# Where the register-addressed sender-row tiles fall in the unit sequence, and their sharing of the `wide` slots with the last group's one-hots

A Trainium2 kernel in Tile, reviewed for correctness before it was run.

## The reference

~~~python
import numpy as np
import jax
import jax.numpy as jnp
def _softmax(x, axis=-1):
    return jax.nn.softmax(x, axis=axis)
def _gelu(x):
    return jax.nn.gelu(x, approximate=True)
def _silu(x):
    return jax.nn.silu(x)
def _sigmoid(x):
    return jax.nn.sigmoid(x)
def _layernorm(x, axis=-1, eps=1e-05):
    m = jnp.mean(x, axis=axis, keepdims=True)
    v = jnp.var(x, axis=axis, keepdims=True)
    return (x - m) / jnp.sqrt(v + eps)
def _scatter_add(tgt, idx, src, axis=0):
    return tgt.at[idx].add(src)
def _segment_sum(src, seg, n):
    return jax.ops.segment_sum(src, seg, n)
kernel_name = 'mk_gnn_resnorm_d1_gnn_r8_5393a1'
def setup_inputs(seed: int=0):
    np.random.seed(seed)
    _w = jnp.asarray
    def _rec_inputs():
        import jax
        import jax.numpy as jnp
        _gk = jax.random.key(seed)
        x = -0.000202 + 1 * jax.random.normal(jax.random.fold_in(_gk, 1), (6250, 128), jnp.float32)
        _s = jax.random.randint(jax.random.fold_in(_gk, 2), (100000,), 0, 6250, jnp.int32)
        _d = jax.random.randint(jax.random.fold_in(_gk, 3), (100000,), 0, 6250, jnp.int32)
        _loop = jnp.arange(6250, dtype=jnp.int32)
        src = jnp.concatenate([_s, _d, _loop])
        dst = jnp.concatenate([_d, _s, _loop])
        _o = jnp.argsort(dst, stable=True)
        src = src[_o]
        dst = dst[_o]
        edge_attr_32 = 0.000196303 + 1.00016 * jax.random.normal(jax.random.fold_in(_gk, 12), (206250, 32), jnp.float32)
        edge_attr_32_n2 = 0.000196303 + 1.00016 * jax.random.normal(jax.random.fold_in(_gk, 13), (206250, 32), jnp.float32)
        edge_weight = jax.random.uniform(jax.random.fold_in(_gk, 14), (206250,), jnp.float32, 0.0, 0.999999)
        return (x, src, dst, edge_attr_32, edge_attr_32_n2, edge_weight)
    x, src, dst, edge_attr_32, edge_attr_32_n2, edge_weight = _rec_inputs()
    def _L0_gnn_setup():
        import jax, jax.numpy as jnp
        import numpy as np
        N_NODES = 6250
        N_EDGES = 100000
        D = 128
        D_RAD = 32
        D_SPH = 32
        NUM_HEADS = 8
        HEAD_DIM = D // NUM_HEADS
        AVG_NUM_NEIGHBORS = 16.0
        key = jax.random.key(seed)
        ks = jax.random.split(key, 17)
        s = lambda fan_in: 1.0 / np.sqrt(fan_in)
        return {'node_feats': jax.random.normal(ks[0], (N_NODES, D), jnp.float32), 'edge_feats': jax.random.normal(ks[1], (N_EDGES, D_RAD), jnp.float32), 'chi_scalar': jax.random.normal(ks[2], (N_EDGES, D_SPH), jnp.float32), 'cutoffs': jax.random.uniform(ks[3], (N_EDGES,), jnp.float32), 'senders': jax.random.randint(ks[4], (N_EDGES,), 0, N_NODES, jnp.int32), 'receivers': jax.random.randint(ks[5], (N_EDGES,), 0, N_NODES, jnp.int32), 'rad_W1': jax.random.normal(ks[6], (D_RAD, D), jnp.float32) * s(D_RAD), 'rad_b1': jnp.zeros((D,), jnp.float32), 'rad_W2': jax.random.normal(ks[7], (D, D), jnp.float32) * s(D), 'rad_b2': jnp.zeros((D,), jnp.float32), 'sph_W1': jax.random.normal(ks[8], (D_SPH, D), jnp.float32) * s(D_SPH), 'sph_b1': jnp.zeros((D,), jnp.float32), 'sph_W2': jax.random.normal(ks[9], (D, D), jnp.float32) * s(D), 'sph_b2': jnp.zeros((D,), jnp.float32), 'Wq': jax.random.normal(ks[10], (D, D), jnp.float32) * s(D), 'Wk': jax.random.normal(ks[11], (D, D), jnp.float32) * s(D), 'Wv': jax.random.normal(ks[12], (D, D), jnp.float32) * s(D)}
    _L0_gnn_all = _L0_gnn_setup()
    _L0_gnn_in = {k: v for k, v in _L0_gnn_all.items() if k in ('rad_W1', 'rad_b1', 'rad_W2', 'rad_b2', 'sph_W1', 'sph_b1', 'sph_W2', 'sph_b2', 'Wq', 'Wk', 'Wv')}
    del _L0_gnn_all
    return {'x': x, 'src': src, 'dst': dst, 'edge_attr_32': edge_attr_32, 'edge_attr_32_n2': edge_attr_32_n2, 'edge_weight': edge_weight, 'L0_gnn_rad_W1': _L0_gnn_in['rad_W1'], 'L0_gnn_rad_b1': _L0_gnn_in['rad_b1'], 'L0_gnn_rad_W2': _L0_gnn_in['rad_W2'], 'L0_gnn_rad_b2': _L0_gnn_in['rad_b2'], 'L0_gnn_sph_W1': _L0_gnn_in['sph_W1'], 'L0_gnn_sph_b1': _L0_gnn_in['sph_b1'], 'L0_gnn_sph_W2': _L0_gnn_in['sph_W2'], 'L0_gnn_sph_b2': _L0_gnn_in['sph_b2'], 'L0_gnn_Wq': _L0_gnn_in['Wq'], 'L0_gnn_Wk': _L0_gnn_in['Wk'], 'L0_gnn_Wv': _L0_gnn_in['Wv']}
def reference(x, src, dst, edge_attr_32, edge_attr_32_n2, edge_weight, L0_gnn_rad_W1, L0_gnn_rad_b1, L0_gnn_rad_W2, L0_gnn_rad_b2, L0_gnn_sph_W1, L0_gnn_sph_b1, L0_gnn_sph_W2, L0_gnn_sph_b2, L0_gnn_Wq, L0_gnn_Wk, L0_gnn_Wv):
    import jax
    import jax.numpy as jnp
    def _L0_gnn_ref(node_feats, edge_feats, chi_scalar, cutoffs, senders, receivers, rad_W1, rad_b1, rad_W2, rad_b2, sph_W1, sph_b1, sph_W2, sph_b2, Wq, Wk, Wv):
        import jax, jax.numpy as jnp
        import numpy as np
        N_NODES = 6250
        N_EDGES = 100000
        D = 128
        D_RAD = 32
        D_SPH = 32
        NUM_HEADS = 8
        HEAD_DIM = D // NUM_HEADS
        AVG_NUM_NEIGHBORS = 16.0
        n_nodes = node_feats.shape[0]
        w_ij = jax.nn.silu(edge_feats @ rad_W1 + rad_b1) @ rad_W2 + rad_b2
        w_ij = w_ij + (jax.nn.silu(chi_scalar @ sph_W1 + sph_b1) @ sph_W2 + sph_b2)
        w_ij = w_ij.reshape(-1, NUM_HEADS, HEAD_DIM)
        q_i = (node_feats @ Wq).reshape(-1, NUM_HEADS, HEAD_DIM)[receivers]
        k_j = (node_feats @ Wk).reshape(-1, NUM_HEADS, HEAD_DIM)[senders]
        alpha = (q_i * w_ij * k_j).sum(axis=-1) / jnp.sqrt(jnp.float32(HEAD_DIM))
        alpha = alpha * cutoffs[:, None]
        v_j = (node_feats @ Wv)[senders].reshape(-1, NUM_HEADS, HEAD_DIM)
        out = jax.ops.segment_sum(alpha[..., None] * v_j, receivers, num_segments=n_nodes) / AVG_NUM_NEIGHBORS
        return out.reshape(-1, NUM_HEADS * HEAD_DIM)
    x = _layernorm(x + _L0_gnn_ref(x, edge_attr_32, edge_attr_32_n2, edge_weight, src, dst, L0_gnn_rad_W1, L0_gnn_rad_b1, L0_gnn_rad_W2, L0_gnn_rad_b2, L0_gnn_sph_W1, L0_gnn_sph_b1, L0_gnn_sph_W2, L0_gnn_sph_b2, L0_gnn_Wq, L0_gnn_Wk, L0_gnn_Wv), axis=-1)
    return x
_drawn_inputs = setup_inputs
def setup_inputs(seed=0):
    import zlib
    import numpy as np
    out = dict(_drawn_inputs(seed))
    spreads = {'L0_gnn_rad_b1': (0.0, 0.646),
     'L0_gnn_rad_b2': (0.0, 0.392),
     'L0_gnn_sph_b1': (0.0, 0.578),
     'L0_gnn_sph_b2': (0.0, 0.361)}
    factors = {}
    for name, (base, spread) in spreads.items():
        noise = np.random.default_rng([zlib.crc32(name.encode()), seed]).standard_normal(out[name].shape)
        drawn = base * np.exp(spread * noise) if base else spread * noise
        out[name] = jnp.asarray(drawn.astype(out[name].dtype))
    for name, factor in factors.items():
        out[name] = (out[name] * factor).astype(out[name].dtype)
    return out
~~~

## The kernel before

This version deadlocked:

~~~text
DeadlockException: Deadlock detected!
Tile wide_31502 (needed by I-31503, InstTensorTensor from kernel.py::499) is waiting for a slot of tag 'wide' (without tag= or offset=, a tile's tag is its name) of pool 'edge' (bufs=3); all of that tag's slots are held by wide_30302, wide_31376, wide_31440.
If the tiles on a line above must be live at the same time, raise bufs= for their tag or give some of them another tag.
  line 862, in kernel: with tile.TileContext(nc) as tc:
~~~

Parts that the change does not touch are left out, as marked.

~~~python
import math
from contextlib import ExitStack
import numpy as np
import concourse.bass as bass
import concourse.tile as tile
from concourse import mybir
from concourse.bass import ds
from concourse.masks import make_identity
from concourse._compat import with_exitstack
F32 = mybir.dt.float32
BF16 = mybir.dt.bfloat16
U8 = mybir.dt.uint8
I32 = mybir.dt.int32
AF = mybir.ActivationFunctionType
OP = mybir.AluOpType
AX = mybir.AxisListType
PSUM = bass.MemoryType.PSUM
DRAM = bass.MemoryType.DRAM
SP = mybir.EngineType.SP
WAIT = mybir.DependencyInfo(mybir.DependencyClass.Sync, mybir.DependencyReason.DATA)
P = 128
N = 6250
D = 128
HEADS = 8
HD = D // HEADS
R = 32
E = 206250
GT = 16
QT = 4
NQ = GT // QT
NG = math.ceil(E / (P * GT))
NT = NG * GT
EG = P * GT
EQ = P * QT
QUADS = math.ceil(E / EQ)
NB = math.ceil(N / P)
NBC = 7
ROWS = (NB + 1) * P
W = 32
LB = 4
U = 6
XU = 6
MSGS = 7
RING = 10
ROW_BYTES = 2 * D * 4
ROW_TILES = 26
ROW_FIRST = 14
ROW_LEAD = 5
ROW_UNIT = 32
CHECK = 20
XL = 3
NEIGHBORS = 16.0
EPS = 1e-5
SCALE = 1.0 / (math.sqrt(HD) * NEIGHBORS)
@with_exitstack
def gnn_kernel(ctx, tc, x, src, dst, weight, edges, rad_W1, rad_b1, rad_W2, rad_b2,
               sph_W1, sph_b1, sph_W2, sph_b2, Wq, Wk, Wv, out):
    nc = tc.nc
    const = ctx.enter_context(tc.tile_pool(name="const", bufs=1))
    dram = ctx.enter_context(tc.tile_pool(name="dram", bufs=1, space=DRAM))
    kv_tab = dram.tile([NB * P, 2 * D], F32, name="kv_tab")
    rel_lin = dram.tile([NT, P], BF16, name="rel_lin")
    acc = dram.tile([ROWS, D], F32, name="acc")
    wkv = const.tile([P, 2 * D], F32, name="wkv")
    wq = const.tile([P, D], F32, name="wq")
    dst_i = const.tile([P, NT], I32, name="dst_i")
    src_i = const.tile([P, NT], I32, name="src_i")
    src_x = const.tile([P, math.ceil(XU * U / GT) * GT], I32, name="src_x")
    at_i = const.tile([ROW_TILES, P], I32, name="at_i")
    scale = const.tile([P, NT], F32, name="scale")
    w1 = const.tile([P, D], F32, name="w1")
    w2 = const.tile([P, 2, D], F32, name="w2")
    b1 = const.tile([P, 2], F32, name="b1")
    b2 = const.tile([P, 2], F32, name="b2")
    bsum = const.tile([P, 1], F32, name="bsum")
    brow = const.tile([3, QT, D], BF16, name="brow")
    onesb = const.tile([3, P], BF16, name="onesb")
    ident = const.tile([P, P], F32, name="ident")
    col = const.tile([P, P], F32, name="col")
    row = const.tile([P, 1], F32, name="row")
    roww = const.tile([P, 1], F32, name="roww")
    ones = const.tile([P, P], F32, name="ones")
    eps = const.tile([P, 1], F32, name="eps")
    rel = const.tile([P, NT], F32, name="rel")
    gb_i = const.tile([1, NG], I32, name="gb_i")
    off = const.tile([P, NG, NQ], F32, name="off")
    rowq = const.tile([P, NG], F32, name="rowq")
    rowp = const.tile([P, NG], F32, name="rowp")
    gb = const.tile([P, NG], F32, name="gb")
    step = const.tile([P, NG - 1], F32, name="step")
    ends = const.tile([P, 8], F32, name="ends")
    general = const.tile([1, 1], I32, name="general")
    gp = ctx.enter_context(tc.tile_pool(name="group", bufs=2))
    ep = ctx.enter_context(tc.tile_pool(name="edge", bufs=2))
    aux = ctx.enter_context(tc.tile_pool(name="aux", bufs=1, space=PSUM))
    side = aux.tile([P, QT * P], F32, name="side")
    colp, rowwp = side[:, :P], side[:, P:P + 1]
    alphas = side[:, 2 * P:2 * P + U * HEADS].rearrange("p (t h) -> p t h", h=HEADS)
    def unit_of(name, bufs, width=D):
        return ep.tile([P, U, width], F32, name=name, bufs=bufs)
    def gather(o, table, index):
        return nc.gpsimd.indirect_dma_start(
            out=o, out_offset=None, in_=table,
            in_offset=bass.IndirectOffsetOnAxis(ap=index, axis=0))
    turn_of_quads = ((0, 0), (0, 1), (0, 2), (1, 0), (0, 3), (1, 2), (1, 1), (2, 0), (1, 3), (2, 1), (2, 2), (2, 3))
    order = [(b + g) * NQ + j for b in range(0, NG, 3) for g, j in turn_of_quads if (b + g) * NQ + j < QUADS]
    order[-7:] = [*range((NG - 2) * NQ, (NG - 1) * NQ), QUADS - 1, QUADS - 3, QUADS - 2]
    units = []
    for a, *rest in (order[i:i + 3] for i in range(0, len(order), 3)):
        units.append([a * QT + t for t in range(QT)])
        if rest:
            b, c = rest
            units[-1] += [b * QT, b * QT + 1]
            units.append([c * QT + t for t in range(QT)] + [b * QT + 2, b * QT + 3])
    UNITS = len(units)
    layers = [[(unit[0] // QT, 0), (unit[0] // QT, 1)] for unit in units]
    for v in range(1, UNITS, 2):
        b = units[v][-1] // QT
        layers[max(v - 2, 0)].append((b, 0))
        layers[v - 1].append((b, 1))
    group_of = [[t // GT for t in unit] for unit in units]
    first = [min(v for v in range(UNITS) if g in group_of[v]) for g in range(NG)]
    last = [max(v for v in range(UNITS) if g in group_of[v]) for g in range(NG)]
    place_of = {t: (v, k) for v, unit in enumerate(units) for k, t in enumerate(unit)}
    row_at = [ROW_FIRST + (n + 1) * (UNITS - 4 - ROW_FIRST) // ROW_TILES for n in range(ROW_TILES)]
    r_of, row_of = {}, {}
    feats_of, relb_of, act_of, kv_of, hot_of, hotT_of, x_of, q_of, msg_of = ({} for _ in range(9))
    po_of, part_of, to_of, tot_of, xT_of, y0_of, kq_of, pick_of, pq_of, pw_of = ({} for _ in range(10))
    def tiles_in(ps, v):
        return ps.rearrange("p (t d) -> p t d", d=D)[:, :len(units[v])]
    def gathers(v, mark=None):
        kv = unit_of("kv", RING, 2 * D)
        for k, t in enumerate(units[v][:U - 1] if v in row_at else units[v]):
            o = gather(kv[:, k, :], kv_tab, src_i[:, t:t + 1])
            if mark is not None and k == 0:
                tc.add_manual_dep(o.ins, mark.ins.name, WAIT, reason="no gather ahead of TensorE")
        kv_of[v] = kv
    def load_rows(v):
        n = next((n for n in range(ROW_TILES) if v <= row_at[n] - ROW_LEAD), None)
        start = (row_at[n - 1] if n else ROW_FIRST) - ROW_LEAD + 1 if n is not None else UNITS
        if v < start:
            return
        slots, pieces = row_at[n] - ROW_LEAD + 1 - start, P // ROW_UNIT
        a, b = ((j * pieces + slots - 1) // slots for j in (v - start, v - start + 1))
        if v == start:
            row_of[row_at[n]] = ep.tile([P, EQ], F32, name="wide", bufs=3)[:, None, :2 * D]
        table = kv_tab.bitcast(U8).rearrange("(o n) b -> o (n b)", o=1)
        for e in range(a * ROW_UNIT, min(b, pieces) * ROW_UNIT, ROW_UNIT):
            _, rows = nc.values_load_multi_w_load_instructions(
                at_i[n:n + 1, e:e + ROW_UNIT], engines=(SP,), min_val=0,
                max_val=(N - 1) * ROW_BYTES, skip_runtime_bounds_check_because="senders are nodes")
            for p in range(ROW_UNIT):
                nc.sync.dma_start(row_of[row_at[n]][e + p:e + p + 1, 0, :].bitcast(U8),
                                  table[:, ds(rows[p], ROW_BYTES)])
    def kv_parts(v):
        n = len(units[v])
        if v not in row_at:
            return [(slice(0, n), kv_of[v][:, :n])]
        return [(slice(0, n - 1), kv_of[v][:, :n - 1]), (slice(n - 1, n), row_of[v])]
    def load_feats(g):
        feats_of[g] = gp.tile([P, EG // 2], F32, name="feats", bufs=3)
        nc.sync.dma_start(feats_of[g], edges[g])
    def quads_in(g):
        return min(NQ, QUADS - g * NQ)
    def load_rel(g):
        relb_of[g] = gp.tile([P, EQ], BF16, name="relb")
        r = rel_lin[g * GT:(g + 1) * GT, :].rearrange("(j t) e -> j (t e)", j=NQ)
        nc.sync.dma_start(relb_of[g], r[:, None, :].to_broadcast([NQ, W, EQ]))
    def pick(g):
        n = quads_in(g)
        pick_of[g] = gp.tile([P, NQ, W], F32, name="pick")
        nc.vector.tensor_tensor(
            pick_of[g][:, :n, :], colp[:, None, :W].to_broadcast([P, n, W]),
            off[:, g, :n, None].to_broadcast([P, n, W]), op=OP.is_equal)
    def turn_q(g, pt):
        n = quads_in(g)
        o = nc.tensor.matmul(pt[:, :n * W], x_of[g], pick_of[g][:, :n, :], start=True, stop=True)
        xT_of[g] = gp.tile([P, P], F32, name="xT")
        return o, lambda: nc.vector.tensor_copy(xT_of[g][:, :n * W], pt[:, :n * W])
    def make_q(g, pt):
        n = quads_in(g) * W
        o = nc.tensor.matmul(pt[:n, :D], xT_of[g][:, :n], wq, start=True, stop=True)
        q_of[g] = gp.tile([P, D], F32, name="q")
        return o, lambda: nc.vector.tensor_copy(q_of[g][:n, :], pt[:n, :D])
    def one_hots_T(g):
        hotT_of[g] = gp.tile([P, EQ], F32, name="hotT")
        nc.vector.tensor_tensor(hotT_of[g], relb_of[g], rowwp.to_broadcast([P, EQ]),
                                op=OP.is_equal)
    def rows_from(table, at):
        return table.bitcast(U8).rearrange("n b -> (n b)")[ds(at, P * D * 4)].rearrange(
            "(p b) -> p b", p=P)
    def load_x(g):
        r_of[g] = nc.values_load(gb_i[:1, g:g + 1], engines=(SP,), min_val=0, max_val=(N - P) * D * 4,
                                 skip_runtime_bounds_check_because="the table is clamped to it")
        x_of[g] = gp.tile([P, D], F32, name="x", bufs=XL + 4)
        nc.sync.dma_start(x_of[g].bitcast(U8), rows_from(x, r_of[g]))
    manual = ctx.enter_context(ExitStack())
    manual.enter_context(tc.manual_schedule())
    nc.sync.dma_start(src_x, src[:, :math.ceil(XU * U / GT) * GT])
    nc.scalar.dma_start(wkv[:, :D], Wk)
    nc.scalar.dma_start(wkv[:, D:], Wv)
    nc.scalar.dma_start(wq, Wq)
    make_identity(nc, ident)
    nc.gpsimd.iota(col, pattern=[[1, P]], base=0, channel_multiplier=0,
                   allow_small_or_imprecise_dtypes=True)
    nc.gpsimd.iota(row, pattern=[[1, 1]], base=0, channel_multiplier=1,
                   allow_small_or_imprecise_dtypes=True)
    nc.vector.memset(ones, 1.0)
    nc.vector.memset(eps, EPS)
    lit = const.tile([P, 1], F32, name="lit")
    nc.scalar.activation(lit, eps, AF.Silu)
    nc.vector.memset(ends, 0.0)
    nc.vector.memset(onesb, 1.0)
    with tc.tile_pool(name="nodes", bufs=1) as nodes, \
            tc.tile_pool(name="nodes_ps", bufs=2, space=PSUM) as nps:
        chunks = [(c, min(QT, NB - c)) for c in range(0, NB, QT)]
        xs_of = {}
        smalls = []
        for i, (w, b, bb) in enumerate(((rad_W2, rad_b1, rad_b2), (sph_W2, sph_b1, sph_b2))):
            smalls += [(w2[:, i, :], w), (b1[:, i:i + 1], b[:, None]), (b2[:, i:i + 1], bb[:, None])]
        for i, w in enumerate((rad_W1, sph_W1, rad_W1, sph_W1)):
            smalls.append((w1[i * R:(i + 1) * R, :], w))
        def load_nodes(k):
            c, n = chunks[k]
            xs = ep.tile([P, EQ], F32, name=("act", "act_b")[k % 2], bufs=4).rearrange("p (t d) -> p t d", d=D)
            xs_of[k, "nodes"] = xs
            full = min(n, N // P - c)
            if full > 0:
                nc.sync.dma_start(xs[:, :full, :],
                                  x[c * P:(c + full) * P, :].rearrange("(p n) d -> p n d", p=P))
            if full < n:
                nc.vector.memset(xs[:, full, :], 0.0)
                nc.sync.dma_start(xs[:N - (c + full) * P, full, :], x[(c + full) * P:, :])
        def gather_x(v):
            xs_of[v, "x"] = xs = unit_of("msg", MSGS)
            for k, t in enumerate(units[v]):
                gather(xs[:, k, :], x, src_x[:, t:t + 1])
        def turn(k, a, n):
            pt = nps.tile([P, QT, P], F32, name="pt", bufs=3)
            for i in range(n):
                nc.tensor.transpose(pt[:, i, :], xs_of[k][:, a + i, :], ident)
            xT_of[k, a] = nodes.tile([P, QT, P], F32, name="xT", bufs=4)
            nc.scalar.activation(xT_of[k, a][:, :n, :], pt[:, :n, :], AF.Copy)
        def k_and_v(k, a, n):
            if a == 0:
                kv_of[k] = unit_of("kv", RING, 2 * D)
            for h in range(0, n, 2):
                m = min(2, n - h)
                pk = nps.tile([P, 2, 2 * D], F32, name="pk", bufs=3)
                for i in range(m):
                    nc.tensor.matmul(pk[:, i, :], xT_of[k, a][:, h + i, :], wkv, start=True, stop=True)
                nc.vector.tensor_copy(kv_of[k][:, a + h:a + h + m, :], pk[:, :m, :])
            return kv_of[k]
        def store(k, kvs):
            c, n = chunks[k]
            nc.sync.dma_start(kv_tab[c * P:(c + n) * P, :].rearrange("(p n) d -> p n d", p=P),
                              kvs[:, :n, :])
        weights = nodes.tile([P, NT], F32, name="weights")
        qb = nodes.tile([P, NG, NQ], F32, name="qb")
        relT = nodes.tile([P, math.ceil(NT / P), P], BF16, name="relT")
        df = scale[:1, :NG * NQ]
        b_in = nodes.tile([3, 2, D], F32, name="b_in")
        b_left = nodes.tile([3, D], F32, name="b_left")
        b_part = nodes.tile([3, D], BF16, name="b_part")
        b_all = nodes.tile([3, D], F32, name="b_all")
        b_row = nodes.tile([3, 3], F32, name="b_row")
        for i, b in enumerate((rad_b2, sph_b2)):
            smalls.append((b_in[:, i, :], b[None, :].to_broadcast([3, D])))
        def bias_rows():
            nc.vector.tensor_tensor(b_left, b_in[:, 0, :], b_in[:, 1, :], op=OP.add)
            for i in range(3):
                nc.vector.tensor_copy(b_part, b_left)
                nc.vector.tensor_scalar(b_row[:, i:i + 1], row[:3], float(i), None, op0=OP.is_equal)
                if i == 0:
                    nc.vector.tensor_scalar(b_all, b_part, b_row[:, 0:1], None, op0=OP.mult)
                else:
                    nc.vector.scalar_tensor_tensor(b_all, b_part, b_row[:, i:i + 1], b_all,
                                                   op0=OP.mult, op1=OP.add)
                if i < 2:
                    nc.vector.tensor_tensor(b_left, b_left, b_part, op=OP.subtract)
            nc.vector.tensor_copy(brow, b_all[:, None, :].to_broadcast([3, QT, D]))
        def firsts():
            nc.vector.tensor_copy(df, dst_i[:1, ::QT])
        def starts():
            pq = nps.tile([P, NG * NQ], F32, name="pb", bufs=1)
            nc.tensor.matmul(pq, ones[:1, :], df, start=True, stop=True)
            nc.vector.tensor_scalar(qb.rearrange("p g j -> p (g j)"), pq, float(N - W), 0.0,
                                    op0=OP.min, op1=OP.max)
        def receivers(part):
            g = slice(part * NG // 4, (part + 1) * NG // 4)
            t = slice(g.start * GT, g.stop * GT)
            relv = rel[:, t].rearrange("p (g j t) -> p g j t", j=NQ, t=QT)
            nc.vector.tensor_copy(rel[:, t], dst_i[:, t])
            nc.vector.tensor_tensor(
                relv, relv, qb[:, g, :, None].to_broadcast([P, g.stop - g.start, NQ, QT]),
                op=OP.subtract)
        def tables():
            nc.vector.tensor_scalar(gb, qb[:, :, 0], float(N - P), None, op0=OP.min)
            nc.vector.tensor_scalar(gb_i, gb[:1], float(D * 4), None, op0=OP.mult)
            load_x(0)
            for j in range(NQ):
                b = slice(j * W, (j + 1) * W)
                nc.vector.tensor_scalar(roww[b, :], row[b, :], float(j * W), None, op0=OP.subtract)
                nc.vector.tensor_tensor(rowq[b], qb[b, :, j], gb[b], op=OP.subtract)
            nc.vector.tensor_scalar(rowq, rowq, roww, None, op0=OP.add)
            nc.vector.tensor_tensor(off, gb[:, :, None].to_broadcast([P, NG, NQ]), qb, op=OP.subtract)
            nc.vector.tensor_scalar(off, off, row, None, op0=OP.add)
            nc.vector.tensor_copy(rowwp, roww)
            nc.vector.tensor_copy(colp, col)
        def steps():
            nc.vector.tensor_tensor(step, gb[:, 1:], gb[:, :NG - 1], op=OP.subtract)
            nc.vector.tensor_scalar(rowp[:, 1:], step, -1.0, row, op0=OP.mult, op1=OP.add)
            nc.vector.memset(rowp[:, :1], -1.0)
        def turn_rel(t):
            n = min(P, NT - t)
            pt = nps.tile([P, QT, P], F32, name="pt", bufs=3)
            nc.tensor.transpose(pt[:n, 0, :], rel[:, t:t + n], ident)
            nc.scalar.activation(relT[:n, t // P, :], pt[:n, 0, :], AF.Copy)
        def store_rel(a, b):
            for i, n in ((slice(a, min(b, NT // P)), P), (slice(NT // P, b), NT % P)):
                if i.start < i.stop:
                    t = slice(i.start * P, i.start * P + (i.stop - i.start) * n)
                    nc.sync.dma_start(rel_lin[t, :].rearrange("(n p) e -> p n e", p=n), relT[:n, i, :])
        def first_rel():
            turn_rel(0)
            store_rel(0, 1)
        AHEAD = RING - 2
# ... lines 328 to 330 left out
        def first_q(f):
            q0.append(nps.tile([P, NG * NQ], F32, name="pb", bufs=1)[:, :D])
# ... lines 333 to 340 left out
        warm = nps.tile([P, NG * NQ], F32, name="pb", bufs=1)
# ... lines 342 to 379 left out
        rows_f = nodes.tile([P, ROW_TILES], F32, name="rows_f")
        for k, v in enumerate(row_at):
            c = units[v][-1]
            nc.vector.tensor_scalar(rows_f[:, k:k + 1], src_i[:, c:c + 1],
                                    float(ROW_BYTES), None, op0=OP.mult)
        pt = nps.tile([P, QT, P], F32, name="pt", bufs=3)
        nc.tensor.transpose(pt[:ROW_TILES, 0, :], rows_f, ident)
        nc.vector.tensor_copy(at_i, pt[:ROW_TILES, 0, :])
        nc.vector.tensor_tensor(bsum, b2[:, 0:1], b2[:, 1:2], op=OP.add)
        store_rel(1, math.ceil(NT / P))
        full = UNITS // 8 * 8
        for v in list(range(8)) + list(range(full, UNITS)):
            for k in range(0, len(units[v]), QT):
                m = min(QT, len(units[v]) - k)
# ... lines 394 to 399 left out
    with tc.tile_pool(name="ps", bufs=1, space=PSUM) as pp:
        def one_hots(g):
            hot_of[g] = gp.tile([P, GT, W], F32, name="hot", bufs=3)
# ... lines 403 to 406 left out
        def after(o, mark, reason):
            tc.add_manual_dep(o.ins, mark.ins.name, WAIT, reason=reason)
# ... lines 409 to 426 left out
        def hidden(s, v=None):
            ph = pp.tile([P, 3, EQ], F32, name="ph", bufs=1)
# ... lines 429 to 435 left out
        def silu(ps, k, q, i):
            act = ep.tile([P, EQ], F32, name="act" if k < 2 else "act_b", bufs=4)
# ... lines 438 to 491 left out
        def wide_one_hots(q):
            t = slice(q * QT, (q + 1) * QT)
            d = gp.tile([P, QT], F32, name="d", bufs=NQ)
            nc.vector.tensor_copy(d, dst_i[:, t])
            nc.vector.tensor_scalar(d, d, gb[:, q // NQ:q // NQ + 1], None, op0=OP.subtract)
            hot_of[q, "wide"] = ep.tile([P, EQ], F32, name="wide", bufs=3).rearrange(
# ... lines 498 to 504 left out
        def place(g):
            to = to_of[g] = gp.tile([P, 2, P], F32, name="to" if g < NG - 1 else "to_end",
# ... lines 507 to 510 left out
        def part_sums(g, po):
            n = quads_in(g) * W
            part_of[g] = gp.tile([P, D], F32, name="part")
            return nc.vector.tensor_copy(part_of[g][:n, :], po[:n, :])
        def sum_group(g, ph, bank):
# ... lines 516 to 520 left out
            tot_of[g] = gp.tile([P, D], F32, name="tot")
# ... lines 522 to 526 left out
        def add_x(g, total):
            start = first_of(g)
            if g == start:
                y0_of[g] = (gp.tile([P, LB, D], F32, name="y0"), gp.tile([P, LB, 2], F32, name="mv"))
            return nc.vector.tensor_tensor(y0_of[start][0][:, g - start, :], total, x_of[g], op=OP.add)
        def moments(g):
            y0, mv = y0_of[first_of(g)]
            k = g - first_of(g)
            st = gp.tile([P, 6], F32, name="st")
            nc.vector.bn_stats(st, y0[:, k, :])
            nc.vector.bn_aggr(mv[:, k, :], st)
        def roots(a, b):
            start = first_of(a)
            sd = gp.tile([P, LB], F32, name="sd")
# ... lines 541 to 543 left out
        def shifts(a, b, sd):
            start, n = first_of(a), b - a
            rs = gp.tile([P, LB], F32, name="rs")
            nc.vector.reciprocal(rs[:, :n], sd[:, :n])
            shift = gp.tile([P, LB], F32, name="shift")
# ... lines 549 to 570 left out
        def outside(o, values, low, high):
            lo = gp.tile([values.shape[0], 2], F32, name="lo", bufs=2)
# ... lines 573 to 582 left out
        def verdict(ps):
# ... lines 584 to 586 left out
            def read():
                found = gp.tile([1, 1], F32, name="found")
# ... lines 589 to 593 left out
        G = NG - 1
        tasks, beside = {}, {}
        def at(v, f):
            tasks.setdefault(v, []).append(f)
        turns = {first[g] - 2: g for g in range(1, NG)}
        makes = {first[g] - 1: g for g in range(1, NG)}
        last_slot = [max(s for s in range(UNITS) for q, _ in layers[s] if q // NQ == g) for g in range(NG)]
        sums = {last[g] + 2: g for g in range(G - 1)}
        closes = {last[g] + 3: g for g in range(G - 1)}
        for g in range(NG):
            if first[g] - 4 >= 0:
                at(first[g] - 4, lambda g=g: pick(g))
            if g < G:
                at(first[g] + 2, lambda g=g: one_hots(g))
                at(last[g] + 1 if g < G - 1 else last[g], lambda g=g: place(g))
            if g < G - 1:
                at(last[g] + 3, lambda g=g: statistics(g))
            if g >= XL:
                at(first[g] - 8, lambda g=g: load_x(g))
                at(last_slot[g - 3], lambda g=g: load_feats(g))
            if g >= 2:
                at(max(first[g - 2] - 1, 0), lambda g=g: load_rel(g))
        for i, f in enumerate(checks):
            at(first[CHECK] + 2 * i, f)
        judged = next(v for v in range(first[CHECK] + 2 * len(checks) + 1, UNITS)
                      if v not in sums and v not in closes)
        for i in range(3):
            at(first[G - 2] + i, lambda q=G * NQ + (0, 2, 1)[i]: wide_one_hots(q))
        at(first[G - 1], lambda: place(G))
        pick(1)
        ph = hidden(0)
# ... lines 625 to 633 left out
        for v in range(UNITS - 2):
            pq_of[v] = pp.tile([P, 2 * EQ], F32, name="pq", bufs=1)
# ... lines 636 to 642 left out
            pw_of[v] = pp.tile([P, 2 * EQ], F32, name="pw", bufs=1)
# ... lines 644 to 656 left out
            for f in beside.get(v, []):
                f()
            if v + AHEAD < UNITS:
                gathers(v + AHEAD, past)
            multiply(v)
# ... lines 662 to 672 left out
            load_rows(v)
            if v == first[G - 1]:
                n = nc.values_load(general, min_val=0, max_val=1)
        a, b = UNITS - 2, UNITS - 1
        pq_of[a] = pp.tile([P, 2 * EQ], F32, name="pq", bufs=1)
        ph = hidden(b, a)
        pw_of[a] = pp.tile([P, 2 * EQ], F32, name="pw", bufs=1)
        weigh(a)
        silus(b, ph)
        end = pp.tile([P, 3, EQ], F32, name="ph", bufs=1)
# ... lines 683 to 691 left out
        pq_of[b] = pp.tile([P, 2 * EQ], F32, name="pq", bufs=1)
# ... lines 693 to 695 left out
        pw_of[b] = pp.tile([P, 2 * EQ], F32, name="pw", bufs=1)
# ... lines 697 to 719 left out
        rs = gp.tile([P, LB], F32, name="rs")
# ... lines 721 to 729 left out
    def general_group(g):
        with tc.tile_pool(name="lg", bufs=1) as lg, tc.tile_pool(name="lb", bufs=1) as lb, \
                tc.tile_pool(name="lps", bufs=1, space=PSUM) as pp:
            feats = lg.tile([P, EG // 2], F32, name="feats_l")
            nc.sync.dma_start(feats, edges[ds(g, 1)].rearrange("o p e -> (o p) e"))
            cols = ds(g * GT, GT)
            src_g = lg.tile([P, GT], I32, name="src_g")
            nc.vector.tensor_copy(src_g, src_i[:, cols])
            dst_g = lg.tile([P, GT], I32, name="dst_g")
            nc.vector.tensor_copy(dst_g, dst_i[:, cols])
            dstf_g = lg.tile([P, GT], F32, name="dstf_g")
            nc.vector.tensor_copy(dstf_g, dst_g)
            scale_g = lg.tile([P, GT], F32, name="scale_g")
            nc.sync.dma_start(scale_g, weight[:, cols])
            nc.vector.tensor_scalar(scale_g, scale_g, SCALE, None, op0=OP.mult)
            for j in range(NQ):
                kv = lb.tile([P, QT, 2 * D], F32, name="kv_l")
                qe = lb.tile([P, QT, D], F32, name="qe_l")
                xe = lb.tile([P, QT, D], F32, name="xe_l")
# ... lines 749 to 751 left out
                px = pp.tile([P, QT, P], F32, name="px_l")
# ... lines 753 to 755 left out
                pq = pp.tile([P, QT, D], F32, name="pq_l")
# ... lines 757 to 760 left out
                act = lb.tile([P, 2, EQ], F32, name="act_l")
                for i in range(2):
                    ph = pp.tile([P, EQ], F32, name="ph_l")
# ... lines 764 to 766 left out
                pt = pp.tile([P, EQ], F32, name="pt_l")
# ... lines 768 to 771 left out
                pw = pp.tile([P, QT, D], F32, name="pw_l")
# ... lines 773 to 777 left out
                alpha = lb.tile([P, QT, HEADS], F32, name="alpha_l")
# ... lines 779 to 787 left out
                for t in range(QT):
                    d = dstf_g[:, j * QT + t:j * QT + t + 1]
                    pd = pp.tile([P, P], F32, name="pd")
                    nc.tensor.transpose(pd, d.to_broadcast([P, P]), ident)
                    same = lb.tile([P, P], F32, name="same")
                    nc.vector.tensor_scalar(same, pd, d, None, op0=OP.is_equal)
                    earlier = lb.tile([P, P], F32, name="earlier")
                    nc.vector.tensor_tensor(earlier, same, before, op=OP.mult)
                    to = lb.tile([P, 4], F32, name="to")
# ... lines 797 to 799 left out
                    to_i = lb.tile([P, 1], I32, name="to_i")
                    nc.vector.tensor_tensor(to_i, to[:, 2:3], d, op=OP.add)
                    ps = pp.tile([P, D], F32, name="ps_l")
                    nc.tensor.matmul(ps, same, msg[:, t, :], start=True, stop=True)
                    part = lb.tile([P, D], F32, name="part_l")
                    nc.scalar.activation(part, ps, AF.Copy)
                    scatter_add(to_i, part)
    def general_rows(r):
        with tc.tile_pool(name="ln", bufs=1) as lp:
            a = lp.tile([P, D], F32, name="a")
            nc.sync.dma_start(a, acc[ds(r, P), :])
            st = lp.tile([P, 6], F32, name="st_l")
            nc.vector.bn_stats(st, a)
            mv = lp.tile([P, 2], F32, name="mv_l")
            nc.vector.bn_aggr(mv, st)
            sd = lp.tile([P, 1], F32, name="sd_l")
            nc.scalar.activation(sd, mv[:, 1:2], AF.Sqrt, bias=eps)
            rs = lp.tile([P, 1], F32, name="rs_l")
            nc.vector.reciprocal(rs, sd)
            y = lp.tile([P, D], F32, name="y_l")
# ... lines 820 to 823 left out
    with held.Else():
        before = const.tile([P, P], F32, name="before")
        nc.vector.tensor_scalar(before, col, row, None, op0=OP.is_lt)
        spare = const.tile([P, 1], F32, name="spare")
# ... lines 828 to 834 left out
_WEIGHTS = ["rad_W1", "rad_b1", "rad_W2", "rad_b2", "sph_W1", "sph_b1", "sph_W2", "sph_b2",
# ... lines 836 to 842 left out
def kernel(**inputs):
# ... lines 844 to 855 left out
    for name, v in given.items():
        v = np.ascontiguousarray(v)
        arrays[f"in_{name}"] = v
        args.append(nc.dram_tensor(f"in_{name}", v.shape, mybir.dt.from_np(v.dtype),
                                   kind="ExternalInput").ap())
    out = nc.dram_tensor("out_0", (N, D), F32, kind="ExternalOutput").ap()
# ... lines 862 to 865 left out
~~~

## The change

In 26 chosen units, the sixth edge tile's K/V rows are fetched by register-addressed DMAs on SP instead of a GpSimd indirect gather, which takes work off the gather queue. These row tiles share the three `wide` slots with the three wide one-hot tiles that the last group needs. The new `row_at` spreads the 26 units between `ROW_FIRST` and the unit just before group `NG - 3` starts. All row tiles are then finished with before the one-hots take the slots for good.

~~~diff
--- before.py
+++ after.py
@@ -121,9 +121,9 @@
     group_of = [[t // GT for t in unit] for unit in units]
     first = [min(v for v in range(UNITS) if g in group_of[v]) for g in range(NG)]
     last = [max(v for v in range(UNITS) if g in group_of[v]) for g in range(NG)]
     place_of = {t: (v, k) for v, unit in enumerate(units) for k, t in enumerate(unit)}
-    row_at = [ROW_FIRST + (n + 1) * (UNITS - 4 - ROW_FIRST) // ROW_TILES for n in range(ROW_TILES)]
+    row_at = [ROW_FIRST + (n + 1) * (first[NG - 3] - 1 - ROW_FIRST) // ROW_TILES for n in range(ROW_TILES)]
     r_of, row_of = {}, {}
     feats_of, relb_of, act_of, kv_of, hot_of, hotT_of, x_of, q_of, msg_of = ({} for _ in range(9))
     po_of, part_of, to_of, tot_of, xT_of, y0_of, kq_of, pick_of, pq_of, pw_of = ({} for _ in range(10))
     def tiles_in(ps, v):
~~~

## The check

The check is the build for the chip, then a run in the instruction-level simulator with its race detector on. The run must end, and the outputs must be finite and agree with the reference within bounds. The ways it can end:

A. it passes
B. a data race: two accesses to the same memory (SBUF, PSUM or DRAM) that nothing orders, a PSUM bank conflict among them
C. a semaphore race: a wait that different increments can meet, or an increment or clear that is not ordered with a wait and can change what the wait sees
D. deadlock or hang: instructions wait on each other for ever, whether the build finds the cycle, the simulator stops, or the run times out
E. NaN or inf turns up in an output or on the way
F. wrong values: finite, but they differ from the reference by more than the check allows
G. a read of memory that was never written or still holds another tile's data, or an access out of bounds
H. the build refuses the kernel: no space, an operand or instruction that the hardware rules do not allow, or a check of the builder such as low-precision accumulation
I. the chip stops the program with an error

## The review, before the run

**Sizes.** `NG` = 101, `QUADS` = 403 and G = 100. The 403 quads make 134 triples of two units each plus one single, so `UNITS` = 269. A block of three groups takes eight units, and its groups start at offsets 0, 2 and 4. Group 98 = `NG - 3` therefore starts at 32·8 + 4 = 260, group 99 at 264 and group 100 at 266.

**The old deadlock.** `row_at[24]` was 255 and `row_at[25]` was 265. The last row tile was first written at unit 251 and needed until at least 265. `wide_one_hots` runs at `first[G - 2] + i`, that is 260, 261 and 262, and its tiles live until the last group. The third one-hot waited on DVE for a slot whose readers come later. This matches the tool's list of one older holder and two recent ones.

**`wide` slots now (least trusted).** The span is 260 − 1 − 14 = 245, so the last entries are 230, 240, 249 and 259. Tile 25 is created at 249 − 5 + 1 = 245 and its last DMA is issued by 254.
- - At 260 only tile 25 can still be live, so one-hots 0 and 1 can take the two free slots at 260 and 261.
- One-hot 2 at 262 needs tile 25's slot, so every reader of unit 259's K and V must be issued before that point.
- K is read by `multiply(v)` at 259. The V reader lies in lines not shown, so its lag has to be inferred.
- - `sums = {last[g] + 2: g ...}` sums a group two units after its last one, so its messages exist by v + 2, here 261.
- `RING` = 10 with `AHEAD` = 8 makes the gather in iteration v reuse the slot of unit v − 2. That points to a lag of about one unit.
- Either way the release precedes 262. Nothing writes a `wide` tile after the one-hots, because `load_rows` gets n = None after 254, sets `start` to `UNITS` and returns.

**Steady state.** The gaps are 9 or 10. Tile n+1 opens at `row_at[n] - 4`, while tile n is read until about `row_at[n] + 2`. The next tile opens no earlier than `row_at[n] + 5`. At most two of three slots are live.

**Row pieces.** For 9 slots, `(j * pieces + slots - 1) // slots` gives 0,1,1,2,2,3,3,4,4,4, so each of the four 32-row pieces is issued exactly once. With 10 slots the sequence also runs from 0 to 4. For n = 0, start is 10 and `row_at[0]` is 23, so slots = 9. All 128 partitions are filled five units before use.

**Consistency of the table.** `gathers`, `kv_parts`, `load_rows` and `rows_f` all derive from the same `row_at`. All 26 values are distinct and lie in 23..259. Each such unit has six tiles; only unit 268 has four. The skipped `kv[:, 5]` is not read, because `kv_parts` substitutes the [P, 1, 256] row view.

**Addresses.** The largest offset is 6249·1024 = 6,398,976. The Trainium skill's VectorE page says the engine computes in fp32 and is exact for integers below 2^24, so the scaled indices are exact. The transpose through `ident` keeps them, and `at_i` has one partition per row tile. The bound `(N - 1) * ROW_BYTES` plus 1024 stays inside `kv_tab`.

**Ordering.** The row DMAs write a Tile-managed tile, and its DVE or GpSimd readers get waits on them. Reusing the slot for a one-hot gets a wait on the row tile's release. `kv_tab` is complete long before unit 10.

**Stale bytes.** Row tiles use only the first 256 of 512 columns, and every access goes through the `:2 * D` view. The one-hots are allocated as new tiles of their own.

**Space and PSUM.** No allocation changed size or count, so SBUF and PSUM use is as before. The remaining doubt is that the earlier build stopped at scheduling. SP register pressure (32 row offsets plus live `r_of` values) and the simulated values were therefore not shown for this form. The change adds nothing to either.

Chances: A 0.79, B 0.03, C 0.01, D 0.07, E 0.01, F 0.03, G 0.02, H 0.03, I 0.01.

Forecast: A.

## The result

The version passed the check. It also gave the right result on a Trainium2 chip.

## Why

The only line changed is `row_at`, and the earlier run decides most of the explanation. That run ended in a slot deadlock on tag `wide` with `bufs=3`. With the new positions the build completes, and the values are right in the simulator and on a Trainium2 chip.

**The old cycle, in code order.** `NG` = 101 and `UNITS` = 269. The old expression gives a last `row_at` of 14 + 251 = 265. Its tile is created in `load_rows` at unit 251 (`row_at[24] - 4`, with `row_at[24]` = 255).

The one-hots come from `at(first[G - 2] + i, ... wide_one_hots(...))`. Group 98 starts at 32·8 + 4 = 260, so they run at units 260, 261 and 262. The code order is therefore row tile, three one-hots, then the row tile's readers at unit 265 or later.

The third one-hot needed the slot that the row tile held. The row tile could be released only by readers behind that one-hot. The first two one-hots held the other slots for the last group. The message fits: one older holder, two close together, and a waiting `InstTensorTensor` at `kernel.py::499`, in the range of `wide_one_hots`. Which printed number is which tile is read from that order, not from a listing.

**The new order.** `first[NG - 3]` is the same group as `first[G - 2]`, so the cap follows the first one-hot by construction. The span is 260 − 1 − 14 = 245, and the last two positions are 249 and 259. At unit 260 only the tile for unit 259 can still be live. One-hots 0 and 1 can take the two free slots, and by one-hot 2 at 262 that tile's slot must be released.

The release is early enough for a reason visible in the code. Unit 259 is the fourth unit of the block of groups 96 to 98. It ends with the second half of quad 3 of group 96, so its row tile feeds group 96, and `last[96]` is 259. `sums = {last[g] + 2: g ...}` sums that group at unit 261, before the third one-hot at 262. The bodies that read V are left out, so this step rests on the summing schedule and on the build accepting it.

**No row tile follows the one-hots.** After unit 254 no `n` satisfies `v <= row_at[n] - ROW_LEAD`. `start` becomes `UNITS` and `load_rows` returns.

**Steady state.** Gaps are 9 or 10 units. A row tile opens at `row_at[n-1] - 4` and is read at `row_at[n]` and shortly after, so at most two are live.

**The values follow the move.** `gathers`, `kv_parts`, `load_rows` and `rows_f` all read `row_at`. The gather skips the sixth tile exactly where `kv_parts` substitutes `row_of[v]`. Every chosen unit, 23 to 259, has six tiles. The largest row offset, 6249·1024 = 6,398,976, is below 2^24, so the fp32 scaling and transpose keep it exact.

**Slips that would break it (not run).** A cap of `first[NG - 2] - 1` gives a last position of 263. Its readers fall after unit 262, and the old cycle returns. A `rows_f` built from other positions than `load_rows` would fetch rows for the wrong edges and give wrong values; a `gathers` that skipped units which `kv_parts` does not replace would leave their sixth tile unwritten. Dropping the `- 1` puts the last tile at 260; whether that still fits depends on lines left out.

**Not settled.** The exact unit of the last V read is not shown, nor whether moving the rows changes the run time.

## On a chip

A simulator pass does not fix when the many one-row DMAs land on a chip: the Trainium skill's DMA page says that DMAs are not ordered across engines and that only the full semaphore count shows the data has landed. The chip run gave the right result here, but one run does not cover every timing, and nothing shown measures the speed.

## The review in hindsight

The forecast was right. The deciding step was placing three things on one unit axis: the old last row tile (created at 251, needed to 265), the one-hots at 260, 261 and 262, and the new last row tile at 259. That explained the earlier message and showed the cycle was gone.

The weakest step was the release of the tile for unit 259. The review turned `sums` into a general lag: "its messages exist by v + 2, here 261", backed by `RING` and `AHEAD`. The code gives a more direct route. Unit 259 is `last[96]` and its sixth tile belongs to group 96, so `sums` applies to it directly and puts the bound at 261.

One wording is loose. "All 128 partitions are filled five units before use" counts when the DMAs are issued, not when they land; the waits on the tile order the landing.

## What to carry to other kernels

When two kinds of tile share a tag and one kind is held to the end of the kernel, put every first write and last read on one trip axis and count live tiles against `bufs=`. A holder whose readers come after the waiter in code order can be a deadlock, as it was here, when no other slot of the tag comes free first. After moving one kind, check that its last read precedes the first claim by the other kind that finds no free slot, and that every table built from the old positions reads the same list. A bound taken from the same group's start as the other kind's, as `first[NG - 3]` is here, is easier to keep right than a fixed distance from the end.
